# A change to a kernel

A Trainium2 kernel in Tile for eight cores. Each change is traced through the code before it is run; then its result is given, and at the end why.

## The inputs

From the reference program:

~~~python
kernel_name = 'mk_conv_seq_d2_conv_nchw512_101b3e'
~~~

The reference program's inputs, by name, type and shape, before any split over the cores:

~~~text
x: bfloat16 [8, 512, 32, 32]
L0_conv_gn_w: bfloat16 [512]
L0_conv_gn_b: bfloat16 [512]
L0_conv_qkv_w: bfloat16 [1536, 512]
L0_conv_qkv_b: bfloat16 [1536]
L0_conv_proj_w: bfloat16 [512, 512]
L0_conv_proj_b: bfloat16 [512]
L1_conv_wq: bfloat16 [512, 512]
L1_conv_wk: bfloat16 [512, 512]
L1_conv_wv: bfloat16 [512, 512]
L1_conv_wo: bfloat16 [512, 512]
L1_conv_ln_w: bfloat16 [512]
L1_conv_ln_b: bfloat16 [512]
~~~

## The kernel

This version passes the check below. Lines that stand in the diff are not repeated here, as marked.

~~~python
import numpy as np
from concourse import mybir, bass
from concourse.masks import make_identity
from concourse.libnrt import PhysicalAddress, get_dma_mask_from_physical, logical_to_physical_core_id
from concourse.kernels.custom_comms.operand import DstId, remote_transfer
BF = mybir.dt.bfloat16
F32 = mybir.dt.float32
FH = mybir.dt.float16
U8 = mybir.dt.uint8
AF = mybir.ActivationFunctionType
ALU = mybir.AluOpType
ET = mybir.EngineType
AX = mybir.AxisListType
PSUM = bass.MemoryType.PSUM
EPS = 1e-5
NPB = 8
def input_shard_spec():
    return {"x": (("core_a", "core_b", "hbm"), None, None, None)}
def attention_order(tasks):
    S_COST, AV_COST, EXP = 0.265, 0.275, 0.925
    t_pe, act_free = 0.0, 0.0
    exp_end, av_end, group_free = {}, {}, {}
    fill_free = [0.0, 0.0]
    order, us, ua = [], 0, 0
    pending = list(tasks)
    done_at = {}
    while us < 64 or ua < 64 or pending:
        cands = []
        if us < 64:
            need = [k for k in tasks if k["deadline"] <= us and k["name"] not in done_at]
            if need:
                ready_s = None
            else:
                ready_s = max([exp_end.get(us - 2, 0.0)] + [done_at[k["name"]] for k in tasks if k["deadline"] == us])
                if us - NPB >= 0 and us - NPB not in av_end:
                    ready_s = None
            if ready_s is not None:
                cands.append((ready_s, 0, "S"))
        if ua < us and ua in exp_end:
            p, jt = ua // 16, ua % 8
            vname = ("v", p, jt // 4)
            if vname in done_at:
                r = max(exp_end[ua] + 0.1, done_at[vname])
                if jt == 0:
                    r = max(r, group_free.get(ua // 8 - 1, 0.0))
                cands.append((r, 1, "A"))
        for k in pending:
            if k["after"] is not None and k["after"] not in group_free:
                continue
            if any(d not in done_at for d in k.get("deps", ())):
                continue
            r = fill_free[0]
            if k["after"] is not None:
                r = max(r, group_free[k["after"]])
            for d in k.get("deps", ()):
                r = max(r, done_at[d])
            urgent = k["deadline"] - us <= 3
            cands.append((r, -1 if urgent else 2, k))
            break
        now = [c for c in cands if c[0] <= t_pe + 1e-9]
        if now:
            c = min(now, key=lambda c: c[1])
        else:
            c = min(cands, key=lambda c: (c[0], c[1]))
            t_pe = max(t_pe, c[0])
        if c[2] == "S":
            t_pe += S_COST
            s = max(t_pe + 0.15, act_free)
            act_free = exp_end[us] = s + EXP
            order.append(("S", us))
            us += 1
        elif c[2] == "A":
            t_pe += AV_COST
            av_end[ua] = t_pe
            if ua % 8 == 7:
                group_free[ua // 8] = t_pe + 1.1
            order.append(("A", ua))
            ua += 1
        else:
            k = c[2]
            t_pe += k["cost"]
            pending.remove(k)
            done_at[k["name"]] = t_pe + 1.0
            fill_free = [fill_free[1], t_pe + 0.9]
            order.append(("F", k["name"]))
    return order
def kernel(tc, ins, outs):
    nc = tc.nc
    out = outs[0]
    x = ins["x"][0].rearrange("c h w -> c (h w)")
    qkv_w, proj_w = ins["L0_conv_qkv_w"], ins["L0_conv_proj_w"]
# ... lines 92 to 101 stand in the diff
        ident = cp.tile([128, 128], BF, name="ident")
# ... lines 103 to 122 stand in the diff
        xTb = cp.tile([128, 8, 512], F32, name="xTb")
        attT = cp.tile([128, 4, 1024], FH, name="attT")
        x1Tb = cp.tile([128, 8, 512], BF, name="x1Tb")
        x1b = cp.tile([128, 4, 1024], BF, name="x1b")
        imp = cp.tile([128, 8], F32, name="imp")
        impc = cp.tile([128, 8], F32, name="impc")
# ... lines 129 to 138 stand in the diff
        pp = ap_es.enter_context(tc.tile_pool(name="pbuf", bufs=NPB))
        atp = ap_es.enter_context(tc.tile_pool(name="attb", bufs=2))
        x_sb = ap.tile([128, 4, 1024], BF, name="x_sb")
        xT = ap.tile([128, 8, 512], BF, name="xT")
        h_sb = ap.tile([128, 4, 1024], FH, name="h_sb")
        wqkvT = ap.tile([128, 4, 1536], BF, name="wqkvT")
        QT = ap.tile([128, 4, 1024], FH, name="QT")
        KT = ap.tile([128, 4, 1024], FH, name="KT")
        vaug = ap.tile([128, 8, 8, 65], FH, name="vaug")
# ... lines 148 to 213 stand in the diff
                for k in range(4):
                    nc.tensor.matmul(ps[:], lhsT=wqkvT[:, k, base + p * 128:base + (p + 1) * 128],
                                     rhs=h_sb[:, k, hf * 512:(hf + 1) * 512], start=(k == 0), stop=(k == 3))
                if kind == "q":
                    nc.vector.tensor_scalar(out=QT[:, p, hf * 512:(hf + 1) * 512], in0=ps[:], scalar1=col(2, p), scalar2=None, op0=ALU.add)
                else:
                    nc.vector.tensor_copy(out=KT[:, p, hf * 512:(hf + 1) * 512], in_=ps[:])
            def v_task(p, g):
                ps = fill()
                for j in range(4):
                    jt = 4 * g + j
# ... lines 225 to 232 stand in the diff
                s = sps.tile([128, 2, 512], F32, tag="s", name="s")
                for a in range(2):
                    nc.tensor.matmul(s[:, a, :], lhsT=KT[64 * a:64 * a + 64, p, jt * 128:(jt + 1) * 128],
                                     rhs=QT[64 * a:64 * a + 64, p, hf * 512:(hf + 1) * 512], start=True, stop=True)
                pt = pp.tile([128, 2, 512], FH, tag="pt", name="pt")
                nc.scalar.activation(pt[:], s[:], AF.Exp, scale=0.125)
                pts[u] = pt
            def a_task(u):
                p, hf, jt = u // 16, (u // 8) % 2, u % 8
                if jt == 0:
                    accs[u // 8] = [aps.tile([128, 4, 128], F32, tag=f"acc{a}", name=f"acc{a}") for a in range(2)]
                acc, pt = accs[u // 8], pts[u]
                for a in range(2):
                    for it in range(4):
                        nc.tensor.matmul(acc[a][:, it, 0:65], lhsT=pt[:, a, it * 128:(it + 1) * 128],
                                         rhs=vaug[:, jt, 2 * p + a, :], start=(jt == 0 and it == 0), stop=(jt == 7 and it == 3))
                if jt == 7:
                    att = atp.tile([128, 4, 2, 64], FH, tag="att", name="att")
                    for a in range(2):
                        lc = lall[:, (u // 8) * 8 + a * 4:(u // 8) * 8 + a * 4 + 4]
                        nc.vector.tensor_copy(out=lc, in_=acc[a][:, :, 64])
                        rl = atp.tile([128, 4], F32, tag=f"rl{a}", name=f"rl{a}")
                        nc.vector.reciprocal(out=rl[:], in_=lc)
# ... lines 256 to 286 stand in the diff
                fns[name] = fn
            def add_qk(kind, p, hf, dl):
# ... lines 289 to 310 stand in the diff
                    if kind == "S":
# ... lines 312 to 341 stand in the diff
        P = lp.tile([128, 2, 256], BF, name="P")
# ... lines 343 to 378 stand in the diff
                ot, hf = chunks[c]
                ps = chp.tile([128, 512], F32, tag="ch", name="ch")
                for k in range(4):
                    nc.tensor.matmul(ps[:], lhsT=wovT[:, k, ot * 128:(ot + 1) * 128], rhs=x1b[:, k, hf * 512:(hf + 1) * 512],
                                     start=(k == 0), stop=False)
                chps[c] = ps
            def chunk_fin(c):
                ot, hf = chunks[c]
                ps = chps[c]
                for s in range(2):
                    nc.tensor.matmul(ps[:], lhsT=delta[:, s, ot * 128:(ot + 1) * 128], rhs=ST[:, s, hf * 512:(hf + 1) * 512],
                                     start=False, stop=(s == 1))
                nc.vector.tensor_tensor(out=yb[:, ot, hf * 512:(hf + 1) * 512], in0=ps[:], in1=x1b[:, ot, hf * 512:(hf + 1) * 512], op=ALU.add)
# ... lines 392 to 485 stand in the diff
                        nc.tensor.matmul(ps[:], lhsT=PT[:, j, i * 128:(i + 1) * 128], rhs=vo[:, j, :], start=(j == 0), stop=(j == 1))
# ... lines 487 to 493 stand in the diff
                for arm in tc.SwitchCoreId([ET.Pool], n=256):
                    rnk = arm.logical % 8
                    dst = logical_to_physical_core_id(arm.logical - rnk, arm.node_id_4, trn_type="TRN2")
                    pa = PhysicalAddress.from_phys(dst)
                    if rnk == 0:
                        cc.wait_entry_barrier(synchronizes=[b[:] for b in big])
                        continue
                    m = get_dma_mask_from_physical(arm.pa.phys, dst)
                    es_ = [e for e in range(16) if m >> e & 1][:8]
                    for c, (ot, hf) in enumerate(chunks):
                        cc.remote_dma_fused([remote_transfer(
                            dst_ids=[DstId(rid=pa.rid, pnc=pa.pnc)], dma_engine_mask=sum(1 << e for e in es_),
                            remote_sem=cc.sems[c].sem, src=yb[:, ot, hf * 512:(hf + 1) * 512], dst=big[c][:, rnk - 1, :])])
                with tc.If(pid == 0):
                    of = out.rearrange("b c h w -> c b (h w)")
                    for c, (ot, hf) in enumerate(chunks):
                        rows, cols = slice(ot * 128, (ot + 1) * 128), slice(hf * 512, (hf + 1) * 512)
                        nc.sync.dma_start(out=of[rows, 0, cols], in_=yb[:, ot, cols])
                        cc.wait_inc(cc.sems[c], 56, acquire=[big[c][:]])
                        nc.sync.dma_start(out=of[rows, 1:8, cols], in_=big[c][:])
~~~

## The check

Each version is built for the chip and then run in the instruction-level simulator with its race detector on. The run must end, and the outputs must be finite and agree with the reference within bounds. A version can fail by a data race, a semaphore race, a deadlock, NaN or inf, wrong values, a read of memory that it has not written, or a refusal by the build. The simulator fills memory that was never written with NaN and refuses most reads of bytes that still belong to an earlier tile. Tile gives a tile its slot at its first write; tiles of one tag take their slots in the order in which the code first writes them, while other ready work may be reordered; a deadlock over slots is found when the kernel is built. The race detector takes semaphore waits and drains, with what follows from them, as order. Queue order serves between TensorE's matmuls and transposes, except in the row-tile case below; on another engine it does not order a compute instruction's write after an earlier compute instruction's read, whatever the distance. It also counts as data races, when nothing orders them, two engines on one PSUM bank and 32-partition quadrant, reads included; two matmuls from different row tiles of one tiling mode into one bank and quadrant; and two Pool instructions in which different Q7 cores both read or both write the same 16 partitions, the cores being counted from each operand's start partition. A wait on an engine's compute instruction covers its earlier compute instructions. Most reads of SBUF or PSUM bytes last written under another tensor's name are refused, padding included.

## Change 1, to the kernel above

~~~diff
--- before.py
+++ after.py
@@ -92,10 +92,10 @@
     wq, wk, wv, wo = (ins["L1_conv_" + n] for n in ("wq", "wk", "wv", "wo"))
     pid = nc.partition_id()
     gmat = np.kron(np.eye(8), np.ones((16, 16)) / 16.0).astype(np.float32)
-    tri = (np.triu(np.ones((128, 128)), 1) * 1e-30).astype(np.float32)
-    gmat_d = nc.inline_tensor(gmat, name="gmat_tab")
-    tri_d = nc.inline_tensor(tri, name="tri_tab")
-    iota_d = nc.inline_tensor(np.tile(np.arange(256, dtype=np.float32), (128, 1)), name="iota_tab")
+    trin = (np.tril(np.ones((128, 128)), -1) * -1e-30).astype(np.float32)
+    rconst = np.tile(128.0 * (7 - np.arange(8)), (128, 1)).astype(np.float32)
+    tabs = np.concatenate([gmat, trin, rconst, np.tile(np.arange(256), (128, 1))], axis=1).astype(np.float32)
+    tabs_d = nc.inline_tensor(tabs, name="tabs_tab")
     from contextlib import ExitStack
     with ExitStack() as es:
         cp = es.enter_context(tc.tile_pool(name="const", bufs=1))
@@ -103,20 +103,24 @@
         identh = cp.tile([128, 128], FH, name="identh")
         identf = cp.tile([128, 128], F32, name="identf")
         onesf = cp.tile([128, 128], F32, name="onesf")
-        onesb = cp.tile([128, 128], BF, name="onesb")
-        G = cp.tile([128, 128], F32, name="G")
-        tri_t = cp.tile([128, 128], F32, name="tri_t")
-        iotaf = cp.tile([128, 256], F32, name="iotaf")
+        onesb = cp.tile([128, 1], BF, name="onesb")
+        nones = cp.tile([128, 1], BF, name="nones")
+        tabs_t = cp.tile([128, 520], F32, name="tabs_t")
+        G, trin_t, rconst_t, iotaf = tabs_t[:, 0:128], tabs_t[:, 128:256], tabs_t[:, 256:264], tabs_t[:, 264:520]
         iota = cp.tile([128, 256], BF, name="iota")
-        mhalf = cp.tile([128, 4], F32, name="mhalf")
+        epsc = cp.tile([128, 2], F32, name="epsc")
+        dum = cp.tile([128, 2], F32, name="dum")
         vrows = cp.tile([32, 128], BF, name="vrows")
-        vec = cp.tile([128, 32], F32, name="vec")
-        bvb = cp.tile([128, 4, 128], BF, name="bvb")
-        pbrow = cp.tile([1, 512], BF, name="pbrow")
-        cb = cp.tile([128, 512], F32, name="cb")
+        vec = cp.tile([128, 24], F32, name="vec")
+        bvr = cp.tile([128, 512], BF, name="bvr")
+        pbr = cp.tile([128, 512], BF, name="pbr")
+        lnb_b = cp.tile([128, 4, 128], BF, name="lnb_b")
         wprojT = cp.tile([128, 4, 512], BF, name="wprojT")
         wqT = cp.tile([128, 4, 512], BF, name="wqT")
         wkT = cp.tile([128, 4, 512], BF, name="wkT")
+        wqc = cp.tile([128, 4, 512], FH, name="wqc")
+        wkc = cp.tile([128, 4, 512], FH, name="wkc")
+        wmean = cp.tile([128, 8], F32, name="wmean")
         woT = cp.tile([128, 4, 512], BF, name="woT")
         wvn = cp.tile([128, 4, 512], BF, name="wvn")
         wovT = cp.tile([128, 4, 512], BF, name="wovT")
@@ -129,10 +133,11 @@
         impm = cp.tile([128, 8], U8, name="impm")
         junk = cp.tile([128, 512], BF, name="junk")
         imprs = cp.tile([128, 1024], F32, name="imprs")
-        dg = cp.tile([128, 8, 128], F32, name="dg")
-        C = cp.tile([128, 8, 1024], BF, name="C")
+        D = [cp.tile([128, max(t, 1) * 128], BF, name=f"D{t}") for t in range(8)]
+        own = cp.tile([128, 8], F32, name="own")
+        dia = cp.tile([128, 8], F32, name="dia")
         lall = cp.tile([128, 64], F32, name="lall")
-        GNW, GNB, QB, VB, LNW, LNB = (lambda k: (lambda t: vec[:, k * 4 + t:k * 4 + t + 1]))(0), None, None, None, None, None
+        dgp = es.enter_context(tc.tile_pool(name="dgp", bufs=2))
         col = lambda k, t: vec[:, k * 4 + t:k * 4 + t + 1]
         ap_es = ExitStack()
         ap = ap_es.enter_context(tc.tile_pool(name="attn", bufs=1))
@@ -148,66 +153,87 @@
         stat = ap.tile([128, 4, 2], F32, name="stat")
         gst = ap.tile([128, 4, 2], F32, name="gst")
         bs = ap.tile([128, 4, 2, 6], F32, name="bs")
-        ag = ap.tile([128, 4, 2], F32, name="ag")
         gv = ap.tile([128, 4], F32, name="gv")
         ga = ap.tile([128, 4], F32, name="ga")
         gb = ap.tile([128, 4], F32, name="gb")
         junk0 = ap.tile([128, 1024], BF, name="junk0")
         for t in range(4):
-            nc.scalar.dma_start(out=x_sb[:, t, :], in_=x[t * 128:(t + 1) * 128, :])
+            nc.sync.dma_start(out=x_sb[:, t, :], in_=x[t * 128:(t + 1) * 128, :])
         for g in (1, 0, 2):
             nc.sync.dma_start(out=wqkvT[:, :, g * 512:g * 512 + 128], in_=qkv_w[g * 512:g * 512 + 128, :], transpose=True)
+        nc.vector.memset(dum[:], 1.0)
+        nc.vector.memset(x1Tb[:, 0, :], 0.0)
+        nc.scalar.activation(dum[:, 1:2], dum[:, 0:1], AF.Sqrt)
         for k, (name, lo) in enumerate((("L0_conv_gn_w", 0), ("L0_conv_gn_b", 0), ("L0_conv_qkv_b", 0),
                                         ("L0_conv_qkv_b", 1024), ("L1_conv_ln_w", 0), ("L1_conv_ln_b", 0))):
+            if k == 3:
+                continue
             nc.gpsimd.dma_start(out=vrows[4 * k:4 * k + 4, :], in_=ins[name][lo:lo + 512].rearrange("(t p) -> t p", p=128))
-        nc.gpsimd.dma_start(out=G[:], in_=gmat_d[:, :])
-        nc.gpsimd.dma_start(out=pbrow[:], in_=ins["L0_conv_proj_b"][:].rearrange("(a o) -> a o", a=1))
-        nc.gpsimd.dma_start(out=tri_t[:], in_=tri_d[:, :])
-        nc.gpsimd.dma_start(out=iotaf[:], in_=iota_d[:, :])
+            if k == 0:
+                nc.gpsimd.dma_start(out=tabs_t[:], in_=tabs_d[:, :])
+        make_identity(nc, ident[:])
+        row = lambda n, lo: ins[n][lo:lo + 512].partition_broadcast(128)
+        nc.gpsimd.dma_start(out=vrows[12:16, :], in_=ins["L0_conv_qkv_b"][1024:1536].rearrange("(t p) -> t p", p=128))
+        nc.gpsimd.dma_start(out=bvr[:], in_=row("L0_conv_qkv_b", 1024))
+        nc.gpsimd.dma_start(out=pbr[:], in_=row("L0_conv_proj_b", 0))
         nc.gpsimd.dma_start(out=wvn[:], in_=wv[:, :].rearrange("(t p) c -> p t c", p=128))
         for g in (1, 0, 2):
             nc.sync.dma_start(out=wqkvT[:, :, g * 512 + 128:(g + 1) * 512], in_=qkv_w[g * 512 + 128:(g + 1) * 512, :], transpose=True)
         nc.sync.dma_start(out=xT[:], in_=x, transpose=True)
-        for dst, src in ((wprojT, proj_w), (woT, wo), (wkT, wk), (wqT, wq)):
+        for dst, src in ((wprojT, proj_w), (wkT, wk), (wqT, wq), (woT, wo)):
             nc.sync.dma_start(out=dst[:], in_=src[:, :], transpose=True)
-        make_identity(nc, ident[:])
+        nc.gpsimd.memset(vaug[:, :, :, 64:65], 1.0)
+        make_identity(nc, identh[:])
         make_identity(nc, identf[:])
-        make_identity(nc, identh[:])
         nc.gpsimd.memset(onesf[:], 1.0)
         nc.gpsimd.memset(onesb[:], 1.0)
-        nc.gpsimd.memset(mhalf[:], -0.5)
-        nc.gpsimd.memset(vaug[:, :, :, 64:65], 1.0)
+        nc.gpsimd.memset(nones[:], -1.0)
+        nc.gpsimd.memset(epsc[:, 0:1], EPS)
+        nc.gpsimd.memset(epsc[:, 1:2], 512 * EPS)
         nc.gpsimd.memset(impc[:], 0.0)
+        nc.gpsimd.memset(own[:], 0.0)
+        nc.gpsimd.tensor_copy(out=iota[:], in_=iotaf)
+        for t in range(8):
+            nc.gpsimd.tensor_tensor(out=xTb[:, t, :], in0=xT[:, t, :], in1=pbr[:], op=ALU.add)
         with ExitStack() as pes:
             sps = pes.enter_context(tc.tile_pool(name="s_ps", bufs=2, space=PSUM))
             aps = pes.enter_context(tc.tile_pool(name="a_ps", bufs=1, space=PSUM))
             fps = pes.enter_context(tc.tile_pool(name="f_ps", bufs=2, space=PSUM))
             fill = lambda: fps.tile([128, 512], F32, tag="f", name="fill")
             filb = lambda: fps.tile([128, 512], BF, tag="f", name="fillb")
-            vps = filb()
-            nc.tensor.transpose(vps[:, 0:24], vrows[0:24, :], ident[0:24, 0:24])
-            nc.vector.tensor_copy(out=vec[:, 0:24], in_=vps[:, 0:24])
-            for t in (0, 1, 3):
+            with tc.manual_schedule(engines={ET.PE, ET.Activation, ET.DVE}):
+                wps = fill()
+                for i in range(14):
+                    nc.tensor.matmul(wps[:], lhsT=x1Tb[:, 0, 0:128], rhs=x1Tb[:, 0, :], start=True, stop=True)
+                vps = filb()
+                nc.tensor.transpose(vps[:, 0:24], vrows[0:24, :], ident[0:24, 0:24])
+                for t in (0, 1, 3):
+                    for hf in range(2):
+                        nc.vector.bn_stats(out=bs[:, t, hf, :], in_=x_sb[:, t, hf * 512:(hf + 1) * 512])
+                    nc.vector.bn_aggr(out=stat[:, t, :], in_=bs[:, t, :, :])
+                    nc.vector.scalar_tensor_tensor(out=stat[:, t, 1:2], in0=stat[:, t, 0:1], scalar=stat[:, t, 0:1],
+                                                   in1=stat[:, t, 1:2], op0=ALU.mult, op1=ALU.add)
+                    if t == 0:
+                        nc.vector.tensor_copy(out=vec[:], in_=vps[:, 0:24])
+                nc.scalar.activation(junk0[:], x_sb[:, 2, :], AF.Copy, scale=1.0 / 1024, accum_out=stat[:, 2, 0:1])
+                nc.scalar.activation(junk0[:], x_sb[:, 2, :], AF.Square, scale=1.0 / 32, accum_out=stat[:, 2, 1:2])
+                gps = fill()
+                nc.tensor.matmul(gps[:, 0:8], lhsT=G, rhs=stat[:].rearrange("p t s -> p (t s)"), start=True, stop=True)
+                nc.vector.tensor_copy(out=gst[:].rearrange("p t s -> p (t s)"), in_=gps[:, 0:8])
+                nc.vector.tensor_tensor(out=gv[:], in0=gst[:, :, 0], in1=gst[:, :, 0], op=ALU.mult)
+                nc.vector.scalar_tensor_tensor(out=gv[:], in0=gst[:, :, 1], scalar=EPS, in1=gv[:], op0=ALU.add, op1=ALU.subtract)
+                nc.scalar.activation(gv[:], gv[:], AF.Sqrt)
+                nc.vector.reciprocal(out=gv[:], in_=gv[:])
+                nc.vector.tensor_tensor(out=ga[:], in0=gv[:], in1=vec[:, 0:4], op=ALU.mult)
+                nc.vector.tensor_tensor(out=gb[:], in0=gst[:, :, 0], in1=ga[:], op=ALU.mult)
+                nc.vector.tensor_tensor(out=gb[:], in0=vec[:, 4:8], in1=gb[:], op=ALU.subtract)
                 for hf in range(2):
-                    nc.vector.bn_stats(out=bs[:, t, hf, :], in_=x_sb[:, t, hf * 512:(hf + 1) * 512])
-                nc.vector.bn_aggr(out=ag[:, t, :], in_=bs[:, t, :, :])
-                nc.vector.scalar_tensor_tensor(out=stat[:, t, 1:2], in0=ag[:, t, 0:1], scalar=ag[:, t, 0:1],
-                                               in1=ag[:, t, 1:2], op0=ALU.mult, op1=ALU.add)
-                nc.vector.tensor_copy(out=stat[:, t, 0:1], in_=ag[:, t, 0:1])
-            nc.scalar.activation(junk0[:], x_sb[:, 2, :], AF.Copy, scale=1.0 / 1024, accum_out=stat[:, 2, 0:1])
-            nc.scalar.activation(junk0[:], x_sb[:, 2, :], AF.Square, scale=1.0 / 32, accum_out=stat[:, 2, 1:2])
-            gps = fill()
-            nc.tensor.matmul(gps[:, 0:8], lhsT=G[:], rhs=stat[:].rearrange("p t s -> p (t s)"), start=True, stop=True)
-            nc.vector.tensor_copy(out=gst[:].rearrange("p t s -> p (t s)"), in_=gps[:, 0:8])
-            nc.vector.tensor_tensor(out=gv[:], in0=gst[:, :, 0], in1=gst[:, :, 0], op=ALU.mult)
-            nc.vector.scalar_tensor_tensor(out=gv[:], in0=gst[:, :, 1], scalar=EPS, in1=gv[:], op0=ALU.add, op1=ALU.subtract)
-            nc.gpsimd.tensor_tensor(out=gv[:], in0=gv[:], in1=mhalf[:], op=ALU.pow)
-            nc.vector.tensor_tensor(out=ga[:], in0=gv[:], in1=vec[:, 0:4], op=ALU.mult)
-            nc.vector.tensor_tensor(out=gb[:], in0=gst[:, :, 0], in1=ga[:], op=ALU.mult)
-            nc.vector.tensor_tensor(out=gb[:], in0=vec[:, 4:8], in1=gb[:], op=ALU.subtract)
-            for t in range(4):
-                nc.vector.tensor_scalar(out=h_sb[:, t, :], in0=x_sb[:, t, :], scalar1=ga[:, t:t + 1], scalar2=gb[:, t:t + 1],
-                                        op0=ALU.mult, op1=ALU.add)
+                    sl = slice(hf * 512, (hf + 1) * 512)
+                    for t in range(3):
+                        nc.vector.tensor_scalar(out=h_sb[:, t, sl], in0=x_sb[:, t, sl], scalar1=ga[:, t:t + 1], scalar2=gb[:, t:t + 1],
+                                                op0=ALU.mult, op1=ALU.add)
+                    nc.scalar.activation(h_sb[:, 3, sl], x_sb[:, 3, sl], AF.Identity, scale=ga[:, 3:4], bias=gb[:, 3:4])
+                nc.scalar.activation(dum[:, 1:2], dum[:, 0:1], AF.Exp)
             def qk_task(kind, p, hf):
                 ps = fill()
                 base = 0 if kind == "q" else 512
@@ -225,8 +251,10 @@
                     for k in range(4):
                         nc.tensor.matmul(ps[:, j * 128:(j + 1) * 128], lhsT=h_sb[:, k, jt * 128:(jt + 1) * 128],
                                          rhs=wqkvT[:, k, 1024 + p * 128:1024 + (p + 1) * 128], start=(k == 0), stop=(k == 3))
-                nc.vector.tensor_copy(out=vaug[:, 4 * g:4 * g + 4, 2 * p:2 * p + 2, 0:64],
-                                      in_=ps[:].rearrange("p (j a d) -> p j a d", j=4, a=2))
+                for j in range(4):
+                    nc.vector.tensor_tensor(out=vaug[:, 4 * g + j, 2 * p:2 * p + 2, 0:64],
+                                            in0=ps[:, j * 128:(j + 1) * 128].rearrange("p (a d) -> p a d", a=2),
+                                            in1=bvr[:, p * 128:(p + 1) * 128].rearrange("p (a d) -> p a d", a=2), op=ALU.add)
             pts, accs, atts = {}, {}, {}
             def s_task(u):
                 p, hf, jt = u // 16, (u // 8) % 2, u % 8
@@ -256,31 +284,30 @@
                         nc.vector.tensor_tensor(out=att[:, :, a, :], in0=acc[a][:, :, 0:64],
                                                 in1=rl[:].unsqueeze(2).to_broadcast([128, 4, 64]), op=ALU.mult)
                     atts[u // 8] = att
+                    if u // 8 < 7:
+                        attT_dma(u // 8)
+            def attT_dma(g):
+                p, hf = g // 2, g % 2
+                nc.sync.dma_start(out=attT[:, p, hf * 512:(hf + 1) * 512].rearrange("c (t i) -> c t i", t=4),
+                                  in_=atts[g][:].rearrange("p t a d -> p (t a d)"), transpose=True)
             def attT_task(g):
                 p, hf = g // 2, g % 2
                 ps = fps.tile([128, 512], FH, tag="f", name="fillh")
                 for it in range(4):
                     nc.tensor.transpose(ps[:, it * 128:(it + 1) * 128], atts[g][:, it, :, :].rearrange("p a d -> p (a d)"), identh[:])
                 nc.vector.tensor_copy(out=attT[:, p, hf * 512:(hf + 1) * 512], in_=ps[:])
-            def cb_task():
-                ps = fill()
-                for k in range(4):
-                    nc.tensor.matmul(ps[:], lhsT=bvb[:, k, :], rhs=wprojT[:, k, :], start=(k == 0), stop=False)
-                nc.tensor.matmul(ps[:], lhsT=onesb[0:1, :], rhs=pbrow[:], start=False, stop=True)
-                nc.vector.tensor_copy(out=cb[:], in_=ps[:])
-                for t in range(8):
-                    nc.gpsimd.tensor_tensor(out=xTb[:, t, :], in0=xT[:, t, :], in1=cb[:], op=ALU.add)
-            def wov_task(k):
-                ps = fill()
-                for m in range(4):
-                    nc.tensor.matmul(ps[:], lhsT=wvn[:, m, k * 128:(k + 1) * 128], rhs=woT[:, m, :], start=(m == 0), stop=(m == 3))
-                nc.vector.tensor_copy(out=wovT[:, k, :], in_=ps[:])
+            def wcen_task(i, k):
+                w, wc, m = ((wkT, wkc), (wqT, wqc))[i] + (wmean[:, 4 * i + k:4 * i + k + 1],)
+                nc.vector.tensor_reduce(out=m, in_=w[:, k, :], axis=AX.X, op=ALU.add)
+                nc.vector.tensor_scalar(out=m, in0=m, scalar1=1.0 / 512, scalar2=None, op0=ALU.mult)
+                nc.vector.tensor_scalar(out=wc[:, k, :], in0=w[:, k, :], scalar1=m, scalar2=None, op0=ALU.subtract)
             def proj_task(t, ps_fn=fill):
                 ps = ps_fn()
                 for k in range(4):
                     nc.tensor.matmul(ps[:], lhsT=attT[:, k, t * 128:(t + 1) * 128], rhs=wprojT[:, k, :], start=(k == 0), stop=(k == 3))
                 nc.vector.tensor_tensor(out=xTb[:, t, :], in0=ps[:], in1=xTb[:, t, :], op=ALU.add)
                 nc.gpsimd.tensor_copy(out=x1Tb[:, t, :], in_=xTb[:, t, :])
+                nc.sync.dma_start(out=x1b[:, :, t * 128:(t + 1) * 128], in_=x1Tb[:, t, :], transpose=True)
             tasks, fns = [], {}
             def add(name, cost, fn, deadline=1000, after=None, deps=()):
                 tasks.append(dict(name=name, cost=cost, deadline=deadline, after=after, deps=deps))
@@ -289,22 +316,13 @@
                 add((kind, p, hf), 1.06, lambda: qk_task(kind, p, hf), dl)
             def add_v(p, g):
                 add(("v", p, g), 1.06, lambda: v_task(p, g), 16 * p + 4 * g + 5)
-            def add_attT(g):
-                add(("attT", g), 0.27, lambda: attT_task(g), after=g)
             add_qk("k", 0, 0, 0); add_qk("q", 0, 0, 0)
             add_qk("k", 0, 1, 4); add_v(0, 0); add_v(0, 1); add_qk("q", 0, 1, 8)
             for p in range(1, 4):
                 add_qk("k", p, 0, 16 * p); add_qk("q", p, 0, 16 * p); add_qk("k", p, 1, 16 * p + 4)
                 add_v(p, 0); add_v(p, 1); add_qk("q", p, 1, 16 * p + 8)
-                add_attT(2 * p - 2)
-                if p == 2:
-                    add(("cb",), 1.3, cb_task)
-                add_attT(2 * p - 1)
-            for k in range(4):
-                add(("wov", k), 1.06, (lambda k: lambda: wov_task(k))(k))
-            add_attT(6)
-            nc.vector.tensor_copy(out=bvb[:], in_=vec[:, 12:16].unsqueeze(2).to_broadcast([128, 4, 128]))
-            nc.vector.tensor_copy(out=iota[:], in_=iotaf[:])
+            for t in range(4):
+                add(("proj", t), 1.06, (lambda t: lambda: proj_task(t))(t), after=6)
             order = attention_order(tasks)
             with tc.manual_schedule(engines={ET.PE, ET.Activation, ET.DVE}):
                 for kind, arg in order:
@@ -312,30 +330,35 @@
                         s_task(arg)
                     elif kind == "A":
                         a_task(arg)
+                        if arg >= 24 and arg % 2 == 0 and arg < 40:
+                            wcen_task((arg - 24) // 8, (arg - 24) // 2 % 4)
+                        if arg == 40:
+                            for k in range(4):
+                                nc.vector.tensor_scalar(out=lnb_b[:, k, :], in0=onesf[:], scalar1=col(5, k), scalar2=512.0 ** -0.5,
+                                                        op0=ALU.mult, op1=ALU.mult)
                     else:
                         fns[arg]()
-                for t in range(4):
-                    proj_task(t)
+                nc.scalar.activation(dum[:, 1:2], dum[:, 0:1], AF.Sqrt)
                 attT_task(7)
         ap_es.close()
-        lp = es.enter_context(tc.tile_pool(name="l1", bufs=1))
+        lp = es.enter_context(tc.tile_pool(name="l1", bufs=1, reuse_waits="tile"))
         yb = lp.tile([128, 4, 1024], BF, name="yb")
         big = [lp.tile([128, 7, 512], BF, name=f"big{c}") for c in range(8)]
         xsel = lp.tile([128, 4, 256], BF, name="xsel")
         S = lp.tile([128, 8, 256], BF, name="S")
         ST = lp.tile([128, 2, 1024], BF, name="ST")
         rank = lp.tile([128, 8], F32, name="rank")
-        qn = lp.tile([128, 2, 512], BF, name="qn")
-        kn = lp.tile([128, 2, 512], BF, name="kn")
-        qnT = lp.tile([128, 4, 256], BF, name="qnT")
-        knT = lp.tile([128, 4, 256], BF, name="knT")
+        kn = lp.tile([128, 2, 512], FH, name="kn")
+        knT = lp.tile([128, 4, 256], FH, name="knT")
+        q2T = lp.tile([128, 4, 256], BF, name="q2T")
+        qsq = lp.tile([128, 4, 256], BF, name="qsq")
         vo = lp.tile([128, 2, 512], BF, name="vo")
-        lbs = lp.tile([128, 4, 6], F32, name="lbs")
-        lag = lp.tile([128, 4, 2], F32, name="lag")
-        lrs = lp.tile([128, 4], F32, name="lrs")
-        lnm = lp.tile([128, 4], F32, name="lnm")
+        lbs = lp.tile([128, 6], F32, name="lbs")
+        lag = lp.tile([128, 2], F32, name="lag")
+        rk = lp.tile([128, 2], F32, name="rk")
+        rq = lp.tile([128, 2], F32, name="rq")
+        Tj = lp.tile([128, 256], F32, name="Tj")
         sc = lp.tile([128, 2, 256], F32, name="sc")
-        mx = lp.tile([128, 2], F32, name="mx")
         nmx = lp.tile([128, 2], F32, name="nmx")
         rsum = lp.tile([128, 2], F32, name="rsum")
         rrs = lp.tile([128, 2], F32, name="rrs")
@@ -343,36 +366,39 @@
         PT = lp.tile([128, 2, 256], BF, name="PT")
         delta = lp.tile([128, 2, 512], BF, name="delta")
         with ExitStack() as pes:
-            chp = pes.enter_context(tc.tile_pool(name="ch_ps", bufs=4, space=PSUM))
-            wp = pes.enter_context(tc.tile_pool(name="w_ps", bufs=3, space=PSUM))
-            rp = pes.enter_context(tc.tile_pool(name="r_ps", bufs=1, space=PSUM))
+            wp = pes.enter_context(tc.tile_pool(name="w_ps", bufs=5, space=PSUM, reuse_waits="tile"))
+            chp = pes.enter_context(tc.tile_pool(name="ch_ps", bufs=2, space=PSUM, reuse_waits="tile"))
+            rp = pes.enter_context(tc.tile_pool(name="r_ps", bufs=1, space=PSUM, reuse_waits="tile"))
             work = lambda: wp.tile([128, 512], F32, tag="w", name="work")
-            workb = lambda n: wp.tile([128, n], BF, tag="w", name="workb")
+            workt = lambda n, dt: wp.tile([128, n], dt, tag="w", name="workt")
             def imp_sq(t):
                 nc.scalar.activation(junk[:], xTb[:, t, :], AF.Square, accum_out=imp[:, t:t + 1])
-            def imp_half(hf):
-                sl = slice(4 * hf, 4 * hf + 4)
-                nc.vector.tensor_scalar(out=impm[:, sl], in0=imp[:, sl], scalar1=3.4e38, scalar2=None, op0=ALU.is_le)
-                nc.vector.copy_predicated(impc[:, sl], impm[:, sl], imp[:, sl])
-                for t in range(4 * hf, 4 * hf + 4):
-                    nc.vector.tensor_scalar(out=dg[:, t, :], in0=identf[:], scalar1=impc[:, t:t + 1], scalar2=None, op0=ALU.mult)
+            dgs = {}
+            def imp_dg(t):
+                nc.vector.tensor_scalar(out=impm[:, t:t + 1], in0=imp[:, t:t + 1], scalar1=3.4e38, scalar2=None, op0=ALU.is_le)
+                nc.vector.copy_predicated(impc[:, t:t + 1], impm[:, t:t + 1], imp[:, t:t + 1])
+                dgs[t] = dgp.tile([128, 128], F32, tag="dg", name="dg")
+                nc.vector.tensor_scalar(out=dgs[t][:], in0=identf[:], scalar1=impc[:, t:t + 1], scalar2=None, op0=ALU.mult)
+            def imp_row(t):
                 ps = work()
-                for j in range(4):
-                    nc.tensor.matmul(ps[:, j * 128:(j + 1) * 128], lhsT=onesf[:], rhs=dg[:, 4 * hf + j, :], start=True, stop=True)
-                nc.scalar.copy(out=imprs[:, hf * 512:(hf + 1) * 512], in_=ps[:])
-            def cmp_range(t, lo, hi):
-                d0, d1 = t * 128, t * 128 + 128
-                for a, b, op in ((lo, min(hi, d0), ALU.is_lt), (max(lo, d1), hi, ALU.is_le)):
-                    if a < b:
-                        nc.vector.tensor_scalar(out=C[:, t, a:b], in0=imprs[:, a:b], scalar1=impc[:, t:t + 1], scalar2=None, op0=op)
-                if lo <= d0 < hi:
-                    nc.vector.scalar_tensor_tensor(out=C[:, t, d0:d1], in0=imprs[:, d0:d1], scalar=impc[:, t:t + 1],
-                                                   in1=tri_t[:], op0=ALU.subtract, op1=ALU.is_lt)
-            def x1_transpose(t):
-                ps = workb(512)
-                for k in range(4):
-                    nc.tensor.transpose(ps[:, k * 128:(k + 1) * 128], x1Tb[:, t, k * 128:(k + 1) * 128], ident[:])
-                nc.scalar.copy(out=x1b[:, :, t * 128:(t + 1) * 128], in_=ps[:].rearrange("p (k n) -> p k n", k=4))
+                nc.tensor.matmul(ps[:, 0:128], lhsT=onesf[:], rhs=dgs[t][:], start=True, stop=True)
+                nc.scalar.copy(out=imprs[:, t * 128:(t + 1) * 128], in_=ps[:, 0:128])
+            def cmp_tile(t):
+                if t:
+                    nc.vector.tensor_scalar(out=D[t][:], in0=imprs[:, 0:t * 128], scalar1=impc[:, t:t + 1], scalar2=0.0,
+                                            op0=ALU.is_ge, op1=ALU.add, accum_out=own[:, t:t + 1])
+                nc.vector.scalar_tensor_tensor(out=junk[:, 0:128], in0=imprs[:, t * 128:(t + 1) * 128], scalar=impc[:, t:t + 1],
+                                               in1=trin_t, op0=ALU.subtract, op1=ALU.is_gt, accum_out=dia[:, t:t + 1])
+            rps = rp.tile([128, 8], F32, name="rps")
+            def rank_mm(t):
+                for a in range(t):
+                    nc.tensor.matmul(rps[:, a:a + 1], lhsT=D[t][:, a * 128:(a + 1) * 128], rhs=nones[:],
+                                     start=(t == 1), stop=(t == 7 and a == 6))
+            def wov_task(k):
+                ps = work()
+                for m in range(4):
+                    nc.tensor.matmul(ps[:], lhsT=wvn[:, m, k * 128:(k + 1) * 128], rhs=woT[:, m, :], start=(m == 0), stop=(m == 3))
+                nc.scalar.copy(out=wovT[:, k, :], in_=ps[:])
             chunks = [(ot, hf) for hf in range(2) for ot in range(4)]
             chps = {}
             def chunk_wov(c):
@@ -392,94 +418,114 @@
             with tc.manual_schedule(engines={ET.PE, ET.Activation, ET.DVE}):
                 for t in range(4):
                     imp_sq(t)
+                    imp_dg(t)
+                    imp_row(t)
                 for t in range(4, 8):
                     proj_task(t, work)
                     imp_sq(t)
-                imp_half(0)
-                for t in range(4):
-                    x1_transpose(t)
-                for t in range(4):
-                    cmp_range(t, 0, 512)
-                imp_half(1)
-                for t in range(4, 8):
-                    x1_transpose(t)
-                rps = rp.tile([128, 8], F32, name="rps")
-                for c in range(4):
-                    chunk_wov(c)
-                for t in range(4):
-                    cmp_range(t, 512, 1024)
-                for t in range(4, 8):
-                    cmp_range(t, 0, 1024)
-                for n in range(8):
-                    for t in range(8):
-                        nc.tensor.matmul(rps[:, n:n + 1], lhsT=C[:, t, n * 128:(n + 1) * 128], rhs=onesb[:, 0:1],
-                                         start=(t == 0), stop=(t == 7))
-                nc.vector.tensor_copy(out=rank[:], in_=rps[:])
+                    if t == 4:
+                        for a in range(4):
+                            cmp_tile(a)
+                    imp_dg(t)
+                    if t > 4:
+                        imp_row(t - 1)
+                        cmp_tile(t - 1)
+                imp_row(7)
+                cmp_tile(7)
+                for k in range(4):
+                    wov_task(k)
+                for t in range(1, 8):
+                    rank_mm(t)
+                nc.vector.tensor_tensor(out=own[:], in0=own[:], in1=dia[:], op=ALU.add)
+                nc.vector.tensor_tensor(out=rank[:], in0=own[:], in1=rconst_t, op=ALU.add)
+                nc.vector.tensor_tensor(out=rank[:, 0:7], in0=rps[:, 0:7], in1=rank[:, 0:7], op=ALU.add)
+                gps_ = [work() for _ in range(2)]
                 for t in range(8):
                     nc.vector.tensor_scalar(out=S[:, t, :], in0=iota[:], scalar1=rank[:, t:t + 1], scalar2=None, op0=ALU.is_equal)
+                    for c in range(4):
+                        nc.tensor.matmul(gps_[c // 2][:, (c % 2) * 256:(c % 2 + 1) * 256], lhsT=x1Tb[:, t, c * 128:(c + 1) * 128],
+                                         rhs=S[:, t, :], start=(t == 0 and c % 2 == 0), stop=(t == 7 and c % 2 == 1))
+                nc.vector.tensor_copy(out=xsel[:, 0:2, :], in_=gps_[0][:].rearrange("p (a n) -> p a n", a=2))
+                nc.scalar.copy(out=xsel[:, 2:4, :], in_=gps_[1][:].rearrange("p (a n) -> p a n", a=2))
+                kps = []
+                for s in range(2):
+                    ps = work()
+                    for k in range(4):
+                        nc.tensor.matmul(ps[:], lhsT=xsel[:, k, s * 128:(s + 1) * 128], rhs=wkc[:, k, :], start=(k == 0), stop=(k == 3))
+                    kps.append(ps)
+                nc.scalar.activation(junk[:], kps[0][:], AF.Square, scale=512.0 ** -0.5, accum_out=lag[:, 0:1])
+                nc.vector.bn_stats(out=lbs[:], in_=kps[1][:])
+                nc.vector.bn_aggr(out=rk[:], in_=lbs[:].unsqueeze(1))
+                nc.vector.tensor_copy(out=lag[:, 1:2], in_=rk[:, 1:2])
+                nc.scalar.activation(rk[:], lag[:], AF.Sqrt, bias=epsc[:, 0:1])
+                nc.vector.reciprocal(out=rk[:], in_=rk[:])
+                nc.scalar.activation(kn[:, 0, :], kps[0][:], AF.Copy, scale=rk[:, 0:1])
+                nc.vector.tensor_scalar(out=kn[:, 1, :], in0=kps[1][:], scalar1=rk[:, 1:2], scalar2=None, op0=ALU.mult)
                 for cc in range(2):
                     ps = work()
                     for c2 in range(2):
                         c = 2 * cc + c2
-                        for t in range(8):
-                            nc.tensor.matmul(ps[:, c2 * 256:(c2 + 1) * 256], lhsT=x1Tb[:, t, c * 128:(c + 1) * 128], rhs=S[:, t, :],
-                                             start=(t == 0), stop=(t == 7))
-                    (nc.scalar.copy if cc else nc.vector.tensor_copy)(
-                        out=xsel[:, 2 * cc:2 * cc + 2, :], in_=ps[:].rearrange("p (a n) -> p a n", a=2))
-                for w, dst, off in ((wkT, kn, 0), (wqT, qn, 2)):
+                        for k in range(4):
+                            nc.tensor.matmul(ps[:, c2 * 256:(c2 + 1) * 256], lhsT=wqc[:, k, c * 128:(c + 1) * 128], rhs=xsel[:, k, :],
+                                             start=(k == 0), stop=(k == 3))
+                    nc.scalar.activation(qsq[:, 2 * cc:2 * cc + 2, :].rearrange("p a n -> p (a n)"), ps[:], AF.Square)
+                    for c2 in range(2):
+                        c = 2 * cc + c2
+                        nc.vector.tensor_scalar(out=q2T[:, c, :], in0=ps[:, c2 * 256:(c2 + 1) * 256], scalar1=col(4, c), scalar2=None, op0=ALU.mult)
+                tps = workt(1024, FH)
+                for k in range(4):
                     for s in range(2):
-                        i = off + s
-                        ps = work()
-                        for k in range(4):
-                            nc.tensor.matmul(ps[:], lhsT=xsel[:, k, s * 128:(s + 1) * 128], rhs=w[:, k, :], start=(k == 0), stop=(k == 3))
-                        nc.vector.bn_stats(out=lbs[:, i, :], in_=ps[:])
-                        nc.vector.bn_aggr(out=lag[:, i, :], in_=lbs[:, i:i + 1, :])
-                        nc.vector.tensor_scalar(out=lrs[:, i:i + 1], in0=lag[:, i, 1:2], scalar1=EPS, scalar2=None, op0=ALU.add)
-                        nc.gpsimd.tensor_tensor(out=lrs[:, i:i + 1], in0=lrs[:, i:i + 1], in1=mhalf[:, 0:1], op=ALU.pow)
-                        nc.vector.scalar_tensor_tensor(out=lnm[:, i:i + 1], in0=lag[:, i, 0:1], scalar=-1.0, in1=lrs[:, i:i + 1],
-                                                       op0=ALU.mult, op1=ALU.mult)
-                        nc.scalar.activation(dst[:, s, :], ps[:], AF.Identity, scale=lrs[:, i:i + 1], bias=lnm[:, i:i + 1])
-                for s in range(2):
-                    ps = workb(1024)
-                    for t in range(8):
-                        nc.tensor.transpose(ps[:, t * 128:(t + 1) * 128], S[:, t, s * 128:(s + 1) * 128], ident[:])
-                    nc.vector.tensor_copy(out=ST[:, s, :], in_=ps[:])
-                for src, dst, eng in ((kn, knT, 0), (qn, qnT, 1)):
-                    ps = workb(1024)
+                        nc.tensor.transpose(tps[:, k * 256 + s * 128:k * 256 + (s + 1) * 128], kn[:, s, k * 128:(k + 1) * 128], identh[:])
+                rqs = work()
+                for i in range(2):
                     for k in range(4):
-                        for s in range(2):
-                            nc.tensor.transpose(ps[:, k * 256 + s * 128:k * 256 + (s + 1) * 128], src[:, s, k * 128:(k + 1) * 128], ident[:])
+                        nc.tensor.matmul(rqs[:, i:i + 1], lhsT=qsq[:, k, i * 128:(i + 1) * 128], rhs=onesb[:], start=(k == 0), stop=(k == 3))
+                for k in range(4):
+                    if k % 2:
+                        nc.scalar.activation(knT[:, k, :], tps[:, k * 256:(k + 1) * 256], AF.Identity, scale=col(4, k), bias=col(5, k))
+                    else:
+                        nc.vector.tensor_scalar(out=knT[:, k, :], in0=tps[:, k * 256:(k + 1) * 256], scalar1=col(4, k), scalar2=col(5, k),
+                                                op0=ALU.mult, op1=ALU.add)
+                nc.scalar.activation(rq[:], rqs[:, 0:2], AF.Sqrt, bias=epsc[:, 1:2])
+                nc.scalar.activation(dum[:, 1:2], dum[:, 0:1], AF.Exp)
+                nc.vector.reciprocal(out=rq[:], in_=rq[:])
+                vps_ = [work() for _ in range(2)]
+                def vo_mm(s):
                     for k in range(4):
-                        if eng == 0:
-                            nc.vector.tensor_scalar(out=dst[:, k, :], in0=ps[:, k * 256:(k + 1) * 256], scalar1=col(4, k), scalar2=col(5, k),
-                                                    op0=ALU.mult, op1=ALU.add)
-                        else:
-                            nc.scalar.activation(dst[:, k, :], ps[:, k * 256:(k + 1) * 256], AF.Identity, scale=col(4, k), bias=col(5, k))
-                vps_ = []
-                for s in range(2):
-                    ps = work()
-                    for k in range(4):
-                        nc.tensor.matmul(ps[:], lhsT=xsel[:, k, s * 128:(s + 1) * 128], rhs=wovT[:, k, :], start=(k == 0), stop=(k == 3))
-                    nc.vector.tensor_copy(out=vo[:, s, :], in_=ps[:])
+                        nc.tensor.matmul(vps_[s][:], lhsT=xsel[:, k, s * 128:(s + 1) * 128], rhs=wovT[:, k, :], start=(k == 0), stop=(k == 3))
+                vo_mm(0)
+                tj = work()
+                for k in range(4):
+                    nc.tensor.matmul(tj[:, 0:256], lhsT=lnb_b[:, k, :], rhs=knT[:, k, :], start=(k == 0), stop=(k == 3))
+                nc.scalar.copy(out=Tj[:], in_=tj[:, 0:256])
                 sp = work()
                 for i in range(2):
                     for k in range(4):
-                        nc.tensor.matmul(sp[:, i * 256:(i + 1) * 256], lhsT=qnT[:, k, i * 128:(i + 1) * 128], rhs=knT[:, k, :],
+                        nc.tensor.matmul(sp[:, i * 256:(i + 1) * 256], lhsT=q2T[:, k, i * 128:(i + 1) * 128], rhs=knT[:, k, :],
                                          start=(k == 0), stop=(k == 3))
-                nc.vector.tensor_scalar(out=sc[:].rearrange("p a n -> p (a n)"), in0=sp[:], scalar1=512.0 ** -0.5, scalar2=80.0,
-                                        op0=ALU.mult, op1=ALU.min)
+                vo_mm(1)
                 for i in range(2):
-                    nc.vector.tensor_scalar(out=sc[:, i, :], in0=sc[:, i, :], scalar1=-80.0, scalar2=-3e38, op0=ALU.max, op1=ALU.max,
-                                            accum_out=mx[:, i:i + 1])
-                nc.vector.tensor_scalar(out=nmx[:], in0=mx[:], scalar1=-1.0, scalar2=None, op0=ALU.mult)
-                for i in range(2):
+                    nc.vector.scalar_tensor_tensor(out=sc[:, i, :], in0=sp[:, i * 256:(i + 1) * 256], scalar=rq[:, i:i + 1], in1=Tj[:],
+                                                   op0=ALU.mult, op1=ALU.add)
+                    nc.vector.tensor_scalar(out=sc[:, i, :], in0=sc[:, i, :], scalar1=-80.0, scalar2=80.0, op0=ALU.max, op1=ALU.min)
+                    nc.vector.tensor_reduce(out=nmx[:, i:i + 1], in_=sc[:, i, :], axis=AX.X, op=ALU.max)
+                    nc.vector.tensor_scalar(out=nmx[:, i:i + 1], in0=nmx[:, i:i + 1], scalar1=-1.0, scalar2=None, op0=ALU.mult)
                     nc.scalar.activation(P[:, i, :], sc[:, i, :], AF.Exp, bias=nmx[:, i:i + 1], accum_out=rsum[:, i:i + 1])
+                for s in range(2):
+                    (nc.scalar.copy if s == 0 else nc.vector.tensor_copy)(out=vo[:, s, :], in_=vps_[s][:])
+                chunk_wov(0)
+                for s in range(2):
+                    ps = workt(1024, BF)
+                    for t in range(8):
+                        nc.tensor.transpose(ps[:, t * 128:(t + 1) * 128], S[:, t, s * 128:(s + 1) * 128], ident[:])
+                    (nc.scalar.copy if s == 0 else nc.vector.tensor_copy)(out=ST[:, s, :], in_=ps[:])
                 nc.vector.reciprocal(out=rrs[:], in_=rsum[:])
-                ps = workb(512)
+                ps = workt(512, BF)
                 for j in range(2):
                     for i in range(2):
                         nc.tensor.transpose(ps[:, j * 256 + i * 128:j * 256 + (i + 1) * 128], P[:, i, j * 128:(j + 1) * 128], ident[:])
                 nc.vector.tensor_copy(out=PT[:].rearrange("p a n -> p (a n)"), in_=ps[:])
+                chunk_wov(1)
                 for i in range(2):
                     ps = work()
                     for j in range(2):
@@ -487,7 +533,7 @@
                     nc.vector.scalar_tensor_tensor(out=delta[:, i, :], in0=ps[:], scalar=rrs[:, i:i + 1], in1=vo[:, i, :],
                                                    op0=ALU.mult, op1=ALU.subtract)
                 for c in range(8):
-                    if c >= 4:
+                    if c >= 2:
                         chunk_wov(c)
                     chunk_fin(c)
             with tc.collective(replica_groups=[list(range(8))], shared_outs=[b[:] for b in big], sems=8) as cc:
~~~

### Trace

1. Hunks in order.
 - Tables: three inline tables become `tabs` [128, 520].
 - Const pool: `onesb` shrinks to [128,1]; new `nones`, `tabs_t`, `epsc`, `dum`, `bvr`, `pbr`, `lnb_b`, `wqc`, `wkc`, `wmean`, `D`, `own`, `dia`; `dg` moves to pool `dgp` with two slots; `C` and `cb` go.
 - Prologue: loads are reordered, PE is warmed up, group norm uses Sqrt plus reciprocal, and a manual schedule covers it.
 - Attention: V bias moves into `vaug`; `attT` and `x1b` come by DMA transpose; `wcen_task` is added; `proj` 0 to 3 become fillers.
 - Tail: pools gain `reuse_waits="tile"`, PSUM splits 5+2+1, ranking uses half the comparisons, and q/k norm uses centred weights.

2. Tables. The widths are 128+128+8+256 = 520, matching `tabs_t`. The slices 0:128, 128:256, 256:264 and 264:520 are access patterns, and their users (`lhsT=G`, `in1=trin_t`, `in_=iotaf`, `in1=rconst_t`) index no further. The `tabs_t` DMA covers every byte.

3. Space. `C` (16384 bytes), `dg` (4096), `cb` (2048) and `bvb` (1024) leave. `D` takes 29*128*2 = 7424, the centred weights 8192, and the rows and `lnb_b` 3072. SBUF does not grow here. PSUM first phase: 2 slots of 2 banks, 2 accumulators, 2 fillers = 8 banks. Second phase: 5+2+1 = 8. `workt(1024, FH)` is 2048 bytes, one bank.

4. `vrows`. Is row 12:16 lost by `continue` at k == 3? No: a separate DMA fills `vrows[12:16, :]`. The transpose reads 24 rows and `vec` is 24 wide; the highest column, `col(5, 3)`, is 23.

5. Warm-up. `x1Tb[:, 0, :]` is written by `nc.vector.memset` before the 14 matmuls. `wps` is never read, and `start=True` makes each overwrite. Later `x1Tb[:, 0, :]` is rewritten by Pool in `proj_task(0)`; Tile tracks that write after the read.

6. Group norm. `bn_aggr` writes mean and variance to `stat[:, t, :]`, then the second entry becomes mean*mean+var, for t = 0, 1, 3; ScalarE writes both entries for t = 2. So `stat` is full before the G matmul. `gv` = E[x²]+EPS-mean², then root and reciprocal, equal to the old power -0.5. `h_sb` tiles 0 to 2 come from DVE and tile 3 from ScalarE, both halves.

7. V bias. Attention weights sum to one, so adding `bvr` to V replaces the old bias term in `cb`; `pbr` goes into `xTb`. Column p*128+a*64+d of `bvr` matches head 2p+a. DVE takes one PSUM and one SBUF input, within the PSUM page's limit. The four readers follow all four j groups in the code, and Tile orders two engines on one bank of a tile.

8. `attT` DMA. `in_` is [128, 512] FH and `out` [128, 4, 128]; out[c,t,i] = in[i, t*128+c], the layout of `attT_task`. Do two transposing streams meet? The Trainium skill's DMA page warns that two descriptor streams transposing together corrupt each other. All the printed ones are on `nc.sync`, one stream. Groups 0 to 6 go by DMA and group 7 by `attT_task(7)`. Projections 0 to 3 need only hf = 0, groups 0, 2, 4, 6; `after=6` places them after `attT_dma(6)` in the code. Projections 4 to 7 follow `attT_task(7)`.

9. `x1b`. out[c,k,n] = x1Tb[n, k*128+c], the same as the removed transposes, over t = 0 to 7.

10. `wcen_task`. arg = 24 gives (0,0), 30 gives (0,3), 32 gives (1,0), 38 gives (1,3): eight calls, all weights written. The mean is over output channels, so k and q have zero mean over channels and the normalisation needs only a sum of squares. `lnb_b` is written at arg 40.

11. `dgp` slots. `imp_dg(6)` needs the slot of 4, freed by `imp_row(4)`, emitted in trip t = 5. `imp_row(4)` waits for `imp_dg(4)`, emitted in trip 4. No cycle: every wait points backward in the code.

12. Ranking. `D[t]` holds 1 where earlier token i has imp >= that of j. Its row sum counts earlier tokens beating j. In `tensor_scalar`, the removed `mx` line used op1 as the reduction; op1 add gives a sum, and scalar2 0.0 is harmless either way. The column sum with -1 plus 128*(7-a) counts later tokens that beat i strictly. Inside the tile, `trin` is -1e-30 for j > i, so ties count only there; the diagonal gives 0 > 0, false. For `scalar_tensor_tensor` the reduction of `accum_out` is not spelled out in the printed lines; a comparison cannot serve as a sensible reducer, so a sum is the natural reading. This stays a small open risk.

13. `rank_mm` flags. t = 1, a = 0 has `start=True` and clears the bits of the whole bank, as the PSUM page states for a first matmul. t = 2, a = 1 then finds its bit clear and overwrites; a = 0 adds. Last trip t = 7, a = 6 overwrites an untouched column. Is column 7 read? No: `rps[:, 0:7]`. `own` column 0 is memset; `dia` has all eight columns. `rank[:, 7]` adds 0.

14. Gather. `gps_` starts at t = 0, c = 0 and c = 2, the two banks; c = 1 and 3 overwrite on clear bits, then all add through t = 7. Right.

15. Norm algebra. `rk` = 1/sqrt(var+EPS). `rq` = 1/sqrt(sum q²+512*EPS), which includes the 512^-0.5 scale. `sc` = rq*(q*w·k)+Tj, with `lnb_b` carrying the scale. The clamp to ±80 remains. `kn` is FH and is transposed through `identh` into an FH tile, so the dtypes agree.

16. Slots of tag "w". Order: gps0, gps1, kps0, kps1, q0, q1, tps, rqs, vps0, tj, sp, vps1, ST0, ST1, PT, delta. q1 takes gps0's slot, tps gps1's, rqs kps0's after `kn`, vps0 kps1's, tj q0's, sp q1's, vps1 tps's after `knT`. ST1 can take tj's slot, freed by the `Tj` copy emitted before it. `chp`: chunk 2 is written after `chunk_fin(0)`. No circular wait.

17. `junk` is written by ScalarE in `imp_sq` and DVE in `cmp_tile`; Tile orders both as writes of one tile.

18. `reuse_waits="tile"` lets the tail overlay the attention pools tile by tile. Its builder code is not shown. `big` is still covered by `shared_outs=[b[:] for b in big]` of `tc.collective`.

19. Weighing. No certain fault is found. The riskiest new access is the unstarted column in `rps`, closed by `start=(t == 1)` clearing the bank first. What remains is the `accum_out` meaning, the reuse option, and top-256 selection with slightly changed rounding. The forecast is that it passes.

Verdict before the run: it passes the check (chance of passing: 77 in 100).

### Result

The version passed the check.

## Why change 1 passed

A near version read memory that it had not written, or went out of bounds:

~~~text
concourse.bass_interp.WorkerFailure: Worker process crashed during simulation: 1 (exit code 1), 2 (exit code 1), 3 (exit code 1), 4 (exit code 1), 5 (exit code 1), 6 (exit code 1), 7 (exit code 1), 8 (exit code 1)
Worker 1 raised RuntimeError: Attempt to read data for sbuf tensor x1Tb_130 (id: 32) accessed memory that's uninitialized
(The other workers' errors are in this exception's `raised`, and on stderr.)
~~~

From that version to this one:

~~~diff
--- before.py
+++ after.py
@@ -308,4 +308,5 @@
                 nc.vector.tensor_tensor(out=xTb[:, t, :], in0=ps[:], in1=xTb[:, t, :], op=ALU.add)
                 nc.gpsimd.tensor_copy(out=x1Tb[:, t, :], in_=xTb[:, t, :])
+                nc.sync.dma_start(out=x1b[:, :, t * 128:(t + 1) * 128], in_=x1Tb[:, t, :], transpose=True)
             tasks, fns = [], {}
             def add(name, cost, fn, deadline=1000, after=None, deps=()):
@@ -415,6 +416,4 @@
                                      start=False, stop=(s == 1))
                 nc.vector.tensor_tensor(out=yb[:, ot, hf * 512:(hf + 1) * 512], in0=ps[:], in1=x1b[:, ot, hf * 512:(hf + 1) * 512], op=ALU.add)
-            for t in range(8):
-                nc.sync.dma_start(out=x1b[:, :, t * 128:(t + 1) * 128], in_=x1Tb[:, t, :], transpose=True)
             with tc.manual_schedule(engines={ET.PE, ET.Activation, ET.DVE}):
                 for t in range(4):
~~~

The easiest place to break was the hand-over from `x1Tb` to `x1b`, which the change moves from four PE transposes per tile to one DMA. In this version the DMA `nc.sync.dma_start(out=x1b[:, :, t * 128:(t + 1) * 128], in_=x1Tb[:, t, :], transpose=True)` stands inside `proj_task`, straight after `nc.gpsimd.tensor_copy(out=x1Tb[:, t, :], in_=xTb[:, t, :])`. Each read of tile t is therefore traced after that tile's write, and Tile makes the DMA wait for the copy.

The near version had the same DMA in a loop over eight tiles placed before the tail's `with tc.manual_schedule(...)`. `proj_task(t, work)` for t = 4 to 7 is called only inside that block. The loop's reads of tiles 4 to 7 were thus written in the code before any write of them, and Tile takes dependencies from code order, so nothing made them wait. The message names a read of `x1Tb_130` that is uninitialized, which fits these tiles; it does not print which one. Tile 0 is not a candidate: the warm-up memset and `proj_task(0)` both precede the loop. The readers of `x1b`, `chunk_wov` and `chunk_fin`, come after all eight calls.

On a chip. No chip run of this version is shown, and a pass in the simulator leaves that open.

The trace in hindsight. The forecast was right, but the deciding place was passed over. Step 9 checks only the layout of `x1b`, "the same as the removed transposes", and never asks whether each `x1Tb` tile is written before its DMA; the line after the Pool copy settles that.

Step 3's conclusion, "SBUF does not grow here", holds, though it rests on a partial list. The list omits the freed `G`, `tri_t`, `iotaf` and `pbrow` and the added `tabs_t` and `Tj`; its own items give 7424 + 8192 + 3072 = 18688 added, besides 1024 for `dgp`, against 23552 freed, and the omitted terms do not reverse that.

Step 12's reading of `accum_out` as a sum was a guess; the pass is consistent with it. Step 18 rests on builder code not printed; the pass settles it for the simulator only.

To carry over. When a transpose by DMA replaces engine transposes, check tile by tile that the write of its source stands earlier in the code than the DMA, especially where some tiles are produced only in a later block.
